# A change to a kernel

A Trainium2 kernel in raw Bass. Each change is traced through the code before it is run; then its result is given, and at the end why.

## The inputs

The reference program's inputs, by name, type and shape:

~~~text
x: float32 [50000, 256]
src: int32 [25000]
dst: int32 [25000]
edge_weight: float32 [25000]
L0_gnn_W1: float32 [256, 256]
L0_gnn_a_src1: float32 [4, 64]
L0_gnn_a_dst1: float32 [4, 64]
L0_gnn_b1: float32 [256]
L0_gnn_W2: float32 [256, 256]
L0_gnn_a_src2: float32 [4, 64]
L0_gnn_a_dst2: float32 [4, 64]
L0_gnn_b2: float32 [256]
L1_gnn_Wq: float32 [256, 256]
L1_gnn_Wk: float32 [256, 256]
L1_gnn_Wv: float32 [256, 256]
L2_gnn_W: float32 [256, 256]
L2_gnn_b: float32 [256]
L2_gnn_mag_w: float32 [1, 256]
L2_gnn_mag_b: float32 [1]
L2_gnn_attn_w: float32 [1, 512]
L3_gnn_W6: float32 [256, 256]
L3_gnn_b6: float32 [256]
L3_gnn_W7: float32 [256, 256]
L3_gnn_b7: float32 [256]
L3_gnn_Wp: float32 [256, 256]
L3_gnn_bp: float32 [256]
~~~

## The kernel

This version passes the check below. Parts that the changes do not touch are left out, as marked.

~~~python
import concourse.bass as bass
from concourse import mybir
from contextlib import ExitStack
F32 = mybir.dt.float32
I32 = mybir.dt.int32
ALU = mybir.AluOpType
ACT = mybir.ActivationFunctionType
AX = mybir.AxisListType
P = 128
D = 256
KB = D // P
UNROLL = 2
G = 4
CH = 7
# ... lines 15 to 19 left out
def hold(eng, sem, value, passed):
    base = 0
    if type(sem) is Running:
        sem, base = sem.sem, sem.base
    if type(value) is int:
        if value > 0:
            eng.wait_ge(sem, base + value)
    else:
        eng.wait_ge(sem, value + base)
        eng.sem_inc(passed, 1)
class Running:
    def __init__(self, sem):
        self.sem, self.base = sem, 0
class At:
    def __init__(self, n, turn, s):
        self.n, self.turn, self.s = n, turn, s
    def back(self, lag):
        return At(self.n - lag, self.turn + (self.s - lag) // UNROLL, (self.s - lag) % UNROLL)
# ... lines 38 to 43 left out
    def alive(self, count):
        return type(self.n) is not int or 0 <= self.n < count
def pipeline(eng, count, depth, body):
    lo = -(-(depth + 2) // UNROLL) * UNROLL
    turns = (count - 1 - lo) // UNROLL
    if turns < 1:
        lo, turns = 0, 0
    for n in range(lo):
        body(At(n, n // UNROLL, n % UNROLL))
    if turns:
        with eng.Fori(0, turns) as k:
            for s in range(UNROLL):
                body(At(k * UNROLL + (lo + s), k + lo // UNROLL, s))
    for n in range(lo + turns * UNROLL, count + depth):
        body(At(n, n // UNROLL, n % UNROLL))
# ... lines 59 to 61 left out
class Chain:
    def __init__(self, eng, sem):
        self.eng, self.sem, self.n = eng, sem, 0
# ... lines 65 to 83 left out
    V = nc.vector
# ... lines 85 to 103 left out
    V = nc.vector
# ... lines 105 to 123 left out
    V = nc.vector
# ... lines 125 to 136 left out
    V = nc.vector
# ... lines 138 to 148 left out
def gnn_program(nc, x, src, dst, edge_weight, W1, a_src1, a_dst1, b1, W2, a_src2, a_dst2, b2,
                Wq, Wk, Wv, WL, bL, mag_w, mag_b, attn_w, W6, b6, W7, b7, Wp, bp, out):
    N, E = x.shape[0], src.shape[0]
    NC = -(-E // (P * CH))
    T = NC * CH
    EP = T * P
# ... lines 155 to 157 left out
    OOB = N + 4096
    NG = T // G
    U = -(-N // (G * P))
    UPART = (N - (U - 1) * G * P) // G
    NCOL = G * U
    assert CQ <= P and NCOL <= 512 and N % G == 0 and T % G == 0
    def dram(name, shape):
        return nc.dram_tensor(name, shape, F32, kind="Internal").ap()
    F1 = dram("F1", (N, F1W))
    F2 = dram("F2", (N + EP, F2W))
# ... lines 168 to 174 stand in the diff
    DSTF = dram("DSTF", (T, P))
    CONT = dram("CONT", (T, P))
    ctx = ExitStack()
    with ctx:
        def sb(name, shape, dt=F32, on=ctx):
            return on.enter_context(nc.sbuf_tensor(name, shape, dt))
        ident = sb("ident", [P, P])
        last_row = sb("last_row", [P, P])
# ... lines 183 to 189 stand in the diff
        w_self = sb("w_self", [P, T, HQ])
        w1 = sb("w1", [P, KB, F2W])
# ... lines 192 to 203 left out
        rbp = sb("rbp", [P, D])
        gcn_const = sb("gcn_const", [P, D])
# ... lines 206 to 212 stand in the diff
        scattered_out = running("scattered")
        placed = ctx.enter_context(nc.semaphore("placed"))
# ... lines 215 to 231 left out
            def sb(self, name, shape, dt=F32):
                return sb(name + self.tag, shape, dt, self.st)
            def ps(self, name, shape, dt=F32):
                return self.st.enter_context(nc.psum_tensor(name + self.tag, shape, dt))
# ... lines 236 to 243 left out
        with Phase() as ph:
# ... lines 245 to 255 left out
            ps_t = ph.ps("ps_t", [P, 512])
# ... lines 257 to 262 left out
            with nc.Block() as block:
                def load_rows(eng, to, flat, n):
                    full, count = n // P, 0
# ... lines 266 to 271 left out
                    if n % P:
                        q = full % P
                        eng.dma_start(to[q:q + 1, full // P, 0:n % P],
                                      flat[full * P:n].rearrange("(a n) -> a n", a=1)).then_inc(s_ids, 16)
# ... lines 276 to 320 left out
                def _(pool):
# ... lines 322 to 332 left out
                    nc.gpsimd.affine_select(out=ident[:, :], in_=ident[:, :], compare_op=ALU.not_equal, fill=1.0,
                                            base=0, pattern=[[-1, P]], channel_multiplier=1).then_inc(s_id, 1)
# ... lines 335 to 372 left out
                def _(dve):
# ... lines 374 to 394 left out
                    dve.wait_ge(s_pe, 6)
# ... lines 396 to 403 stand in the diff
                    link(V.tensor_copy(relu_bt[:, :, :].rearrange("p a b -> p (a b)"), ps_t[:, 0:D]))
                    dve.sem_inc(s_v, 1)
                    dve.wait_ge(s_pe, 9)
                    link(V.tensor_tensor(gcn_const[:, :], ps_t[:, 256:512], rbp[:, :], ALU.add))
                    for w, a, b in ((w1, av[0], av[1]), (w2, av[2], av[3])):
                        for off, vec in ((D, a), (D + 4, b)):
                            for k in range(KB):
                                link(V.tensor_tensor(prod[:, k, :], w[:, k, 0:D], vec[:, :], ALU.mult))
                                link(V.tensor_reduce(w[:, k, off:off + 4],
                                                     prod[:, k, :].rearrange("p (h c) -> p h c", h=4),
                                                     axis=AX.X, op=ALU.add))
# ... lines 415 to 444 left out
        with Phase() as ph:
# ... lines 446 to 455 left out
            own_row = ph.sb("own_row", [NP_, NJ, PW], I32)
            edge_row = ph.sb("edge_row", [P, T, PW], I32)
# ... lines 458 to 460 left out
            t7_out = ph.sem("t7_out")
# ... lines 462 to 479 stand in the diff
                        .then_inc(s_iota, 1)
                    nc.gpsimd.iota(own_row[:, :, :], [[1, NJ], [0, PW]], base=0, channel_multiplier=NJ)\
                        .then_inc(s_iota, 1)
                    nc.gpsimd.iota(edge_row[:, :, :], [[P, T], [0, PW]], base=N, channel_multiplier=1)\
                        .then_inc(s_iota, 1)
                    bound = pool.to_reg(N - 1)
                    pool.wait_ge(s_iota, 3)
                    pool.wait_ge(place_out, 16)
                    for t in range(T):
                        nc.gpsimd.indirect_dma_start(
                            out=PLACE, in_=edge_row[:, t, :], in_offset=None,
# ... lines 491 to 494 left out
                def _(dve):
# ... lines 496 to 508 left out
                    def group(at):
                        hold(dve, hots_used, at.n - 1, ph.passed["dve"])
                        for t in range(G):
                            col = bass.ds(at.n * G + t, 1)
# ... lines 513 to 534 left out
        with Phase() as ph:
            xin = ph.sb("xin", [P, 2, G, D])
            xb = ph.sb("xb", [P, 2, G, D])
            x1 = ph.sb("x1", [P, 2, G, D])
# ... lines 539 to 547 left out
            sq = ph.sb("sq", [P, G, D])
            ho = ph.sb("ho", [P, 2, G, F2W])
            x3o = ph.sb("x3o", [P, 2, G, D])
            oo = ph.sb("oo", [P, 2, G, D])
# ... lines 552 to 554 left out
            rt, nm = ph.sb("rt", [P, 2, 3 * G]), ph.sb("nm", [P, 2, 2 * G])
            n2, em, th = ph.sb("n2", [P, G]), ph.sb("em", [P, G]), ph.sb("th", [P, G])
# ... lines 557 to 562 stand in the diff
            f1_out, f2_out, h2_out = ph.slots("f1_out", 2), ph.slots("f2_out", 2), ph.slots("h2_out", 2)
# ... lines 564 to 570 stand in the diff
                np_ = UPART if at.n == U - 1 else P
                return (table[at.n * G * P:at.n * G * P + G * np_, :].rearrange("(p r) w -> p (r w)", r=G), np_)
# ... lines 573 to 579 left out
            READ = {"b": s["f2_h"], "a": s["f1_h"], "c": s["hr_h"]}
# ... lines 581 to 593 left out
            with nc.Block() as block:
                @block.sync
                def _(sp):
                    ps = ph.passed["sp"]
                    def unit(at):
# ... lines 599 to 619 left out
                        if j.alive(U):
                            view, np_ = rows_of(HL, j)
                            hold(sp, s["ho"], j.n + 1, ps)
                            sp.dma_start(view, flat(ho, j.slot, np_)).then_inc(hl_out[j.slot], 16)
                            view, np_ = rows_of(X3, j)
                            hold(sp, s["x3"], j.n + 1, ps)
                            sp.dma_start(view, flat(x3o, j.slot, np_)).then_inc(x3_out[j.slot], 16)
                            view, np_ = rows_of(out, j)
                            hold(sp, s["oo"], j.n + 1, ps)
                            sp.dma_start(view, flat(oo, j.slot, np_)).then_inc(o_out[j.slot], 16)
                    pipeline(sp, U, 4, unit)
                    for group in (f1_out, f2_out, h2_out, hl_out, x3_out, o_out):
                        for k in range(2):
                            sp.wait_ge(group[k], 16 * ((U + 1 - k) // 2))
                @block.gpsimd
# ... lines 635 to 640 stand in the diff
                    cells = PLACE.rearrange("n (w a) -> (n w) a", a=1)
                    share = -(-T // U)
                    def find_places(n):
                        for t in range(n * share, min((n + 1) * share, T)):
                            for k in range(2):
                                nc.gpsimd.indirect_dma_start(
                                    out=place[:, t, k:k + 1], out_offset=None, in_=cells,
                                    in_offset=bass.IndirectOffsetOnAxis(ap=place_ix[:, t, k:k + 1], axis=0),
                                    bounds_check=bound, oob_is_err=False).then_inc(place_in, 16)
                    def unit(at):
                        j = at.back(4)
                        if j.alive(U):
                            hold(pool, s["x3"], j.n + 1, pp)
                            hold(pool, o_out[j.slot], 16 * j.use, pp)
                            nc.gpsimd.tensor_tensor(oo[:, j.slot, :, :], x3o[:, j.slot, :, :],
                                                    wide(gcn_const, D, G), ALU.add).then_inc(s["oo"], 1)
# ... lines 657 to 665 left out
                        if b.alive(U):
# ... lines 667 to 674 left out
                            last.then_inc(s["x1"], 1)
# ... lines 676 to 720 left out
                def _(act):
                    pa = ph.passed["act"]
                    act.wait_ge(s["pad"], 1)
                    nc.scalar.activation(warm[:, :], warm[:, :], ACT.Exp).then_inc(s["warm"], 1)
                    act.wait_ge(s["warm"], 1)
# ... lines 726 to 730 left out
                    def copy_f2(b, q):
                        hold(act, s["mmb_h"], b.n * 2 + (q + 1), pa)
                        nc.scalar.activation(f2o[:, b.slot, 2 * q:2 * q + 2, :], mm[PAIR["b", q]][:, :, 0:F2W],
                                             ACT.Copy).then_inc(s["f2_h"], 1)
                    def unit(at):
# ... lines 736 to 741 left out
                        if d.alive(U):
# ... lines 743 to 746 left out
                            nc.scalar.activation(em[:, :], em[:, :], ACT.Exp, scale=-1.0).then_inc(s["sq"], 1)
# ... lines 748 to 758 left out
                        for r in range(G):
                            if a.alive(U):
                                relu = nc.scalar.activation(h1[:, r, :], xin[:, a.slot, r, :], ACT.Relu,
                                                            bias=nm[:, at.slot, r:r + 1],
                                                            scale=rt[:, at.slot, r:r + 1])
                                if r % 2:
                                    relu.then_inc(s["h1_h"], 1)
                            if d.alive(U) and r == 1:
                                hold(act, s["unc"], d.n + 1, pa)
                                nc.scalar.activation(th[:, :], unc[:, :], ACT.Tanh).then_inc(s["tanh"], 1)
# ... lines 769 to 772 left out
                        if c.alive(U):
                            hold(act, h2_out[c.slot], 16 * c.use, pa)
                            for r in range(G):
                                last = nc.scalar.activation(h2[:, c.slot, r, :], x1[:, c.slot, r, :], ACT.Relu,
                                                            bias=nm[:, at.slot, G + r:G + r + 1],
                                                            scale=rt[:, at.slot, G + r:G + r + 1])
                            last.then_inc(s["h2"], 1)
                        if a.alive(U):
                            hold(act, f1_out[a.slot], 16 * a.use, pa)
                            hold(act, s["zm"], a.n - 1, pa)
                            for q in range(2):
                                hold(act, s["mma_h"], a.n * 2 + (q + 1), pa)
                                nc.scalar.activation(f1o[:, a.slot, 2 * q:2 * q + 2, 0:F2W],
                                                     mm[PAIR["a", q]][:, :, 0:F2W], ACT.Copy)\
                                    .then_inc(s["f1_h"], 1)
                        if c.alive(U):
                            copy_turned(at, "c", c, 2)
                        if d.alive(U):
                            hold(act, hl_out[d.slot], 16 * d.use, pa)
                            for r in range(G):
                                last = nc.scalar.activation(ho[:, d.slot, r, :], hr[:, r, :], ACT.Copy,
                                                            scale=fac[:, r:r + 1])
                            last.then_inc(s["ho"], 1)
                    pipeline(act, U, 3, unit)
                @block.vector
                def _(dve):
# ... lines 799 to 808 left out
                    def unit(at):
# ... lines 810 to 824 left out
                        if d.alive(U):
                            hold(dve, s["ho"], d.n, pv)
                            for q in range(2):
                                hold(dve, s["mmc_h"], d.n * 2 + (q + 1), pv)
                                V.tensor_tensor(hr[:, 2 * q:2 * q + 2, :], mm[PAIR["c", q]][:, :, 0:F2W],
                                                wide(rbl, F2W, 2), ALU.add).then_inc(s["hr_h"], 1)
                            hold(dve, s["hr_h"], d.n * 2 + 2, pv)
                            V.tensor_scalar(em[:, :], hr[:, :, 258], -87.0, None, ALU.max).then_inc(s["em"], 1)
# ... lines 833 to 840 left out
                        if a.alive(U) or c.alive(U):
                            V.scalar_tensor_tensor(nm[:, at.slot, :], mean[:, :], -0.5, rsq[:, 0:2 * G],
                                                   ALU.mult, ALU.mult).then_inc(s["stats"], 1)
                        steps = magnitude(nc, link, fac[:, :], em[:, :], rsq[:, 2 * G:3 * G], un[:, :], unc[:, :],
                                          n2[:, :])
                        if d.alive(U):
                            take(steps)
                            dve.sem_inc(s["unc"], 1)
# ... lines 849 to 853 left out
                            for r in range(G):
                                last = V.scalar_tensor_tensor(x3o[:, d.slot, r, :], hr[:, r, 0:D], ga[:, r:r + 1],
                                                              x1[:, d.slot, r, :], ALU.mult, ALU.add)
                            last.then_inc(s["x3"], 1)
                        if at.back(-1).alive(U):
                            x_stats(at.back(-1))
                        if b.alive(U):
                            hold(dve, s["x1"], b.n + 1, pv)
                            for r in range(G):
                                V.bn_stats(st[:, G + r, :], x1[:, b.slot, r, :])
                    pipeline(dve, U, 3, unit)
                    dve.wait_ge(place_in, 32 * T)
# ... lines 866 to 871 stand in the diff
            raw_s = sb(f"raw_s{Phase.count}", [P, T, width], on=gathered)
            raw_d = sb(f"raw_d{Phase.count}", [P, T, width], on=gathered)
            with Phase() as ph:
                got = ph.sb("got", [P, 2, CH, 2, width])
                got_in, taken = gathered_in[0], ph.sem("taken")
                view = table.rearrange("n (q w) -> (n q) w", w=width)
                with nc.Block() as block:
                    @block.gpsimd
                    def _(pool):
                        pp = ph.passed["pool"]
                        bound = pool.to_reg(table.shape[0] * piece - 1)
                        def chunk(at):
                            sl = at.slot
                            hold(pool, taken, at.n - 1, pp)
                            for r in range(CH):
                                tile = at.n * CH + r
                                for k, col in ((0, col_src), (1, col_dst)):
                                    nc.gpsimd.indirect_dma_start(
                                        out=got[:, sl, r, k, :], out_offset=None, in_=view,
                                        in_offset=bass.IndirectOffsetOnAxis(ap=index[:, tile, col:col + 1], axis=0),
# ... lines 892 to 906 left out
            with Phase() as ph:
# ... lines 908 to 926 left out
                with nc.Block() as block:
# ... lines 928 to 949 left out
                    def _(dve):
# ... lines 951 to 1004 left out
                        link(V.tensor_reduce(both_mx[:, :], eq[:, :, :].rearrange("p (k m) q -> p k (m q)", k=2),
                                             axis=AX.X, op=ALU.max))
# ... lines 1007 to 1023 left out
        class EdgePass(Phase):
            def __init__(self, width, gathers, table, scatters=False):
                self.width, self.gathers, self.out, self.scatters = width, gathers, table, scatters
            def __enter__(self):
# ... lines 1028 to 1035 left out
                self.warm = self.sb("warm", [P, 1])
# ... lines 1037 to 1040 left out
                self.done = {k: self.sem(k) for k in ("msg", "acc", "rows", "used", "put", "start",
                                                      "warm", "ch")}
                return self
            def step(self, *names):
                for k in names:
                    self.done[k] = self.sem(k)
            def start_pool(self, pool):
# ... lines 1048 to 1050 left out
                nc.gpsimd.memset(self.warm[:, :], 0.0).then_inc(self.done["start"], 1)
                pool.wait_ge(self.done["start"], 1)
            def start_act(self, act):
                act.wait_ge(self.done["start"], 1)
                nc.scalar.activation(self.warm[:, :], self.warm[:, :], ACT.Exp).then_inc(self.done["warm"], 1)
                act.wait_ge(self.done["warm"], 1)
            def control(self, sp, at):
                ps = self.passed["sp"]
                if type(at.n) is int and at.n == 0:
                    sp.wait_ge(self.done["start"], 1)
# ... lines 1061 to 1067 left out
            def gather(self, pool, at, k, bound, free, count):
                pp, (table, col) = self.passed["pool"], self.gathers[k]
                hold(pool, free, count, pp)
                for t in range(G):
                    tile = at.n * G + t
                    nc.gpsimd.indirect_dma_start(
                        out=self.got[k][:, at.slot, t, :], out_offset=None, in_=table,
                        in_offset=bass.IndirectOffsetOnAxis(ap=index[:, tile, col:col + 1], axis=0),
# ... lines 1076 to 1106 left out
            def select(self, dve, at):
                hold(dve, self.ctl_in[at.slot], 32 * (at.use + 1), self.passed["dve"])
                nc.vector.tensor_tensor(self.sel[:, at.slot, :, :],
                                        self.drow[:, at.slot, :].rearrange("p (t q) -> p t q", t=G),
                                        dst_col[:, bass.ds(at.n * G, G)].unsqueeze(2).to_broadcast([P, G, P]),
                                        ALU.is_equal).then_inc(self.done["msg"], 1)
            def accumulate(self, pe, at, t):
# ... lines 1114 to 1119 left out
                acc = self.acc[t % 2][:, 0:self.width]
# ... lines 1121 to 1125 left out
                nc.tensor.matmul(acc, self.carry[:, sl, t * P:(t + 1) * P], before, start=False,
                                 stop=True).then_inc(d["acc"], 1)
# ... lines 1128 to 1271 left out
        with EdgePass(D + HQ, [(F2, 7), (x, 1)], H2) as ph:
# ... lines 1273 to 1276 left out
            x1 = ph.sb("x1", [P, 2, G, D])
# ... lines 1278 to 1280 left out
            rt, nm = ph.sb("rt", [P, 2, G]), ph.sb("nm", [P, 2, G])
            fe_in, x1_out = ph.slots("fe_in", 2), ph.slots("x1_out", 2)
            with nc.Block() as block:
# ... lines 1284 to 1295 left out
                def _(sp):
                    ps = ph.passed["sp"]
                    def group(at):
# ... lines 1299 to 1304 left out
                        if j.alive(NG):
                            hold(sp, d["x1"], j.n + 1, ps)
                            sp.dma_start(edge_rows(XE1, j), x1[:, j.slot, :, :]).then_inc(x1_out[j.slot], 16)
# ... lines 1308 to 1315 left out
                def _(dve):
# ... lines 1317 to 1319 left out
                    def group(at):
# ... lines 1321 to 1324 left out
                        if b.alive(NG):
# ... lines 1326 to 1333 left out
                            V.tensor_tensor(x1[:, sl, :, :], o[:, :, :], ph.got[1][:, sl, :, :], ALU.add)\
                                .then_inc(d["x1"], 1)
# ... lines 1336 to 1342 left out
                            V.scalar_tensor_tensor(nm[:, sl, :], mean[:, :], -0.5, rt[:, sl, :],
                                                   ALU.mult, ALU.mult).then_inc(d["stats"], 1)
# ... lines 1345 to 1371 left out
        with EdgePass(D + NH, [(H2, 7), (H2, 8)], HL) as ph:
# ... lines 1373 to 1388 left out
            sq = ph.sb("sq", [P, G, D])
            em, n2, fac = ph.sb("em", [P, G]), ph.sb("n2", [P, G]), ph.sb("fac", [P, G])
            st, mean, dm = ph.sb("st", [P, G, 6]), ph.sb("mean", [P, G]), ph.sb("dm", [P, G])
            var, ra = ph.sb("var", [P, 2 * G]), ph.sb("ra", [P, 2 * G])
            rt, nm = ph.sb("rt", [P, 2, 2 * G]), ph.sb("nm", [P, 2, G])
# ... lines 1394 to 1399 left out
            with nc.Block() as block:
# ... lines 1401 to 1430 left out
                def _(pe):
                    pp = ph.passed["pe"]
                    def group(at):
# ... lines 1434 to 1437 left out
                        for t in range(G):
                            n = at.n * G + t
                            if at.alive(NG):
                                hold(pe, d["ht"], n, pp)
                                turn(nc, ph.got[0][:, at.slot, t, :], tp[:, 0:2, :])
                                turn(nc, ph.got[1][:, at.slot, t, :], tp[:, 2:4, :]).then_inc(d["tp"], 1)
# ... lines 1444 to 1462 left out
                def _(dve):
# ... lines 1464 to 1467 left out
                    def group(at):
# ... lines 1469 to 1478 left out
                        if f.alive(NG):
# ... lines 1480 to 1482 left out
                            V.tensor_scalar(em[:, :], hr[:, :, 258], -87.0, None, ALU.max).then_inc(d["hr"], 1)
# ... lines 1484 to 1516 left out
                        if v.alive(NG):
                            V.scalar_tensor_tensor(nm[:, v.slot, :], mean[:, :], -0.5, rsq[:, 0:G],
                                                   ALU.mult, ALU.mult).then_inc(d["stats"], 1)
# ... lines 1520 to 1528 left out
                def _(act):
                    pa = ph.passed["act"]
                    ph.start_act(act)
                    def group(at):
# ... lines 1533 to 1537 left out
                        for t in range(G):
# ... lines 1539 to 1563 left out
                            if f.alive(NG) and t == 0:
# ... lines 1565 to 1569 left out
                                last.then_inc(d["sq"], 1)
                            if v.alive(NG) and t == 2:
                                hold(act, d["stats"], v.n + 1, pa)
                                hold(act, d["tp3"], v.n * G - G, pa)
                                for r in range(G):
                                    last = nc.scalar.activation(h[:, v.slot, r, :], x2[:, v.slot, r, :], ACT.Relu,
                                                                bias=nm[:, v.slot, r:r + 1], scale=rt[:, v.slot, r:r + 1])
# ... lines 1577 to 1579 left out
        with EdgePass(D + 2, [(HL, 7)], X3) as ph:
# ... lines 1581 to 1585 left out
            sq = ph.sb("sq", [P, G, D])
            den, n2, th = ph.sb("den", [P, G]), ph.sb("n2", [P, 2, G]), ph.sb("th", [P, G])
            var, ra, rt = ph.sb("var", [P, G]), ph.sb("ra", [P, G]), ph.sb("rt", [P, G])
            un, unc = ph.sb("un", [P, G]), ph.sb("unc", [P, G])
            ga, gb, gc = ph.sb("ga", [P, G]), ph.sb("gb", [P, G]), ph.sb("gc", [P, G])
            he_in, xe_in = ph.slots("he_in", 2), ph.slots("xe_in", 2)
            with nc.Block() as block:
# ... lines 1593 to 1617 left out
                def _(dve):
# ... lines 1619 to 1621 left out
                    def group(at):
# ... lines 1623 to 1632 left out
                        if c.alive(NG):
# ... lines 1634 to 1637 left out
                            V.tensor_scalar(unc[:, :], un[:, :], 1e-15, None, ALU.max).then_inc(d["unc"], 1)
# ... lines 1639 to 1668 left out
                def _(act):
                    pa = ph.passed["act"]
                    ph.start_act(act)
                    def group(at):
# ... lines 1673 to 1675 left out
                        for t in range(G):
                            if at.alive(NG):
                                ph.take_rows(act, at, t)
                            if c.alive(NG) and t == 0:
                                hold(act, d["unc"], c.n + 1, pa)
                                nc.scalar.activation(th[:, :], unc[:, :], ACT.Tanh).then_inc(d["tanh"], 1)
                        if b.alive(NG):
                            hold(act, d["hc"], b.n + 1, pa)
                            hold(act, d["sq"], b.n, pa)
                            hold(act, d["unc"], b.n - 1, pa)
                            for t in range(G):
                                last = nc.scalar.activation(sq[:, t, :], hc[:, b.slot, t, :], ACT.Square,
                                                            accum_out=n2[:, b.slot, t:t + 1])
# ... lines 1689 to 1696 stand in the diff
                self.sel = self.sb("sel", [P, 2, G, P])
                self.mask = self.sb("mask", [P, 2, G, P])
# ... lines 1699 to 1705 stand in the diff
                self.done = {k: self.sem(k) for k in ("start", "sel", "acc", "agg", "put")}
                return self
            def step(self, *names):
                for k in names:
                    self.done[k] = self.sem(k)
            def control(self, sp, at):
                hold(sp, self.done["sel"], at.n - 1, self.passed["sp"])
                sp.dma_start(self.drow[:, at.slot, :], DSTF[bass.ds(at.n * G, G), :].rearrange("t p -> (t p)")
                             .partition_broadcast(P)).then_inc(self.ctl_in[at.slot], 16)
            def gather(self, pool, at, bound, free, count):
                hold(pool, free, count, self.passed["pool"])
                for t in range(G):
# ... lines 1718 to 1724 stand in the diff
            def select(self, dve, at):
                pv, sl, V = self.passed["dve"], at.slot, nc.vector
                hold(dve, self.ctl_in[sl], 16 * (at.use + 1), pv)
                hold(dve, self.done["acc"], at.n * G - G, pv)
                hold(dve, self.done["agg"], at.n * G - G, pv)
                drow = self.drow[:, sl, :].rearrange("p (t q) -> p t q", t=G)
                for t in range(G):
                    col = bass.ds(at.n * G + t, 1)
                    V.tensor_scalar(self.sel[:, sl, t, :], drow[:, t, :], dst_col[:, col], norm[:, col],
                                    ALU.is_equal, ALU.mult)
                V.tensor_tensor(self.mask[:, sl, :, :], drow,
                                dst_before[:, bass.ds(at.n * G, G)].unsqueeze(2).to_broadcast([P, G, P]),
                                ALU.is_equal).then_inc(self.done["sel"], 1)
            def accumulate(self, pe, at, t, values):
# ... lines 1739 to 1759 stand in the diff
                hold(eng, self.put_out[at.slot], each * at.use, passed)
            def __exit__(self, *err):
                for pair in (self.got_in, self.put_out) if self.scatters else (self.got_in,):
# ... lines 1763 to 1769 stand in the diff
            zt = ph.sb("zt", [P, 2, KB, G * P])
            st, mean, dm = ph.sb("st", [P, G, 6]), ph.sb("mean", [P, G]), ph.sb("dm", [P, G])
            var, ra = ph.sb("var", [P, G]), ph.sb("ra", [P, G])
            rt, nm = ph.sb("rt", [P, 2, G]), ph.sb("nm", [P, 2, G])
            m6 = [ph.ps(f"m6{k}", [P, G * P]) for k in range(KB)]
            m7 = [ph.ps(f"m7{k}", [P, 2, D]) for k in range(2)]
            with nc.Block() as block:
                @block.gpsimd
                def _(pool):
                    nc.gpsimd.memset(ph.agg[:, :, :, :], 0.0).then_inc(d["start"], 1)
                    bound = pool.to_reg(ph.table.shape[0] - 1)
                    def group(at):
                        ph.gather(pool, at, bound, d["h"], at.n - 1)
                    unrolled(pool, NG, 0, group)
# ... lines 1784 to 1796 stand in the diff
                def _(dve):
                    link = Chain(dve, d["ch"])
                    pv = ph.passed["dve"]
                    V = nc.vector
# ... lines 1801 to 1813 stand in the diff
                            hold(dve, d["h"], at.n - 1, pv)
                            for t in range(G):
                                last = V.bn_stats(st[:, t, :], ph.got[:, sl, t, :])
                            link(last)
                            take(layernorm_stats(nc, link, st, mean[:, :], dm[:, :], var[:, :]))
# ... lines 1819 to 1830 stand in the diff
                                    hold(pe, d["h"], b.n + 1, pp)
                                ph.accumulate(pe, b, t, h)
                            if c.alive(NG):
                                o, k = divmod(t, KB)
                                if t == 0:
                                    hold(pe, d["agg"], (c.n + 1) * G, pp)
                                if k == 0:
                                    hold(pe, d["zt"], c.n * KB + (o - 1), pp)
                                last = nc.tensor.matmul(m6[o][:, :], w6[:, k, o * P:(o + 1) * P],
                                                        ph.agg[:, c.slot, k, :], start=(k == 0), stop=(k == KB - 1))
                                if k == KB - 1:
                                    last.then_inc(d["m6"], 1)
                            if e.alive(NG):
                                if t == 0:
                                    hold(pe, d["zt"], (e.n + 1) * KB, pp)
                                if t % 2 == 0:
                                    hold(pe, d["put"], e.n * 2 + (t // 2 - 1), pp)
# ... lines 1848 to 1859 stand in the diff
                            ph.free_put(act, e, pa)
                        for o in range(KB):
                            if c.alive(NG):
                                hold(act, d["m6"], c.n * KB + (o + 1), pa)
                                nc.scalar.activation(zt[:, c.slot, o, :], m6[o][:, :], ACT.Relu,
                                                     bias=b6_col[:, o:o + 1]).then_inc(d["zt"], 1)
                            if e.alive(NG):
# ... lines 1867 to 1882 stand in the diff
            xb = ph.sb("xb", [P, G, D])
            yt = ph.sb("yt", [P, 2, KB, G * P])
            mm = [ph.ps(f"mm{k}", [P, 2, D]) for k in range(2)]
            e_in = ph.slots("e_in", 2)
            with nc.Block() as block:
                @block.gpsimd
                def _(pool):
                    nc.gpsimd.memset(ph.agg[:, :, :, :], 0.0).then_inc(d["start"], 1)
                    bound = pool.to_reg(ph.table.shape[0] - 1)
                    last_node = pool.to_reg(N - 1)
# ... lines 1893 to 1910 left out
                def _(sp):
                    def group(at):
# ... lines 1913 to 1915 left out
                        if c.alive(NG):
                            hold(sp, d["xb"], c.n - 1, ph.passed["sp"])
                            sp.dma_start(xe[:, c.slot, :, :], edge_rows(X3, c)).then_inc(e_in[c.slot], 16)
# ... lines 1919 to 1965 left out
                def _(act):
                    pa = ph.passed["act"]
                    def group(at):
# ... lines 1969 to 1971 left out
                        for o in range(KB):
                            nc.scalar.activation(yt[:, c.slot, o, :], ph.agg[:, c.slot, o, :], ACT.Relu,
                                                 bias=b7_col[:, o:o + 1]).then_inc(d["yt"], 1)
# ... lines 1975 to 1994 left out
~~~

## The check

Each version is built for the chip and then run in the instruction-level simulator with its race detector on. The run must end, and the outputs must be finite and agree with the reference within bounds. A version can fail by a data race, a semaphore race, a deadlock, NaN or inf, wrong values, a read of memory that it has not written, or a refusal by the build. The simulator fills memory that was never written with NaN and refuses most reads of bytes that still belong to an earlier tile. The race detector takes semaphore waits and drains, with what follows from them, as order. Queue order serves between TensorE's matmuls and transposes, except in the row-tile case below; on another engine it does not order a compute instruction's write after an earlier compute instruction's read, whatever the distance. It also counts as data races, when nothing orders them, two engines on one PSUM bank and 32-partition quadrant, reads included; two matmuls from different row tiles of one tiling mode into one bank and quadrant; and two Pool instructions in which different Q7 cores both read or both write the same 16 partitions, the cores being counted from each operand's start partition. A wait on an engine's compute instruction covers its earlier compute instructions. Most reads of SBUF or PSUM bytes last written under another tensor's name are refused, padding included.

## Change 1, to the kernel above

~~~diff
--- before.py
+++ after.py
@@ -168,7 +168,7 @@
     H2 = dram("H2", (N + EP, D))
     HL = dram("HL", (N + EP, F2W))
     X3 = dram("X3", (N + EP, D))
-    T7 = dram("T7", (N + EP, D))
+    T7 = dram("T7", (P + EP, D))
     XE1 = dram("XE1", (EP, D))
     XE2 = dram("XE2", (EP, D))
     PLACE = nc.dram_tensor("PLACE", (N, PW), I32, kind="Internal").ap()
@@ -183,7 +183,7 @@
         dst_col = sb("dst_col", [P, T])
         ew = sb("ew", [P, T])
         norm = sb("norm", [P, T])
-        index = sb("index", [P, T, 9], I32)
+        index = sb("index", [P, T, 10], I32)
         place_ix = sb("place_ix", [P, T, 2], I32)
         place = sb("place", [P, T, 2], I32)
         w_edge = sb("w_edge", [P, T, HQ])
@@ -206,7 +206,7 @@
         b6_col = sb("b6_col", [P, KB])
         b7_col = sb("b7_col", [P, KB])
         dst_before = sb("dst_before", [P, T])
-        t7_const = sb("t7_const", [P, 4, D])
+        t7_const = sb("t7_const", [P, D])
         def running(name):
             return [Running(ctx.enter_context(nc.semaphore(f"{name}{i}"))) for i in range(2)]
         gathered_in = [running("gathered_a"), running("gathered_b")]
@@ -396,8 +396,7 @@
                     link(V.tensor_copy(relu_bt[:, :, :].rearrange("p a b -> p (a b)"), ps_t[:, 0:D]))
                     dve.sem_inc(s_v, 1)
                     dve.wait_ge(s_pe, 7)
-                    for r in range(4):
-                        link(V.tensor_copy(t7_const[:, r, :], ps_t[:, 256:512]))
+                    link(V.tensor_copy(t7_const[:, :], ps_t[:, 256:512]))
                     link(V.tensor_scalar(relu_b[:, :], rb7[:, :], 0.0, None, ALU.max))
                     dve.sem_inc(s_v, 1)
                     dve.wait_ge(s_pe, 8)
@@ -462,18 +461,11 @@
             with nc.Block() as block:
                 @block.sync
                 def _(sp):
-                    full = N // (G * P)
-                    rest = N - full * G * P
                     sp.wait_ge(s_iota, 3)
                     sp.dma_start(PLACE.rearrange("(p j) w -> p (j w)", p=NP_),
                                  own_row[:, :, :].rearrange("p j w -> p (j w)")).then_inc(place_out, 16)
-                    with sp.Fori(0, full) as k:
-                        sp.dma_start(T7[bass.ds(k * (G * P), G * P), :].rearrange("(p r) w -> p (r w)", r=G),
-                                     t7_const[:, :, :].rearrange("p r w -> p (r w)")).then_inc(t7_out, 16)
-                    if rest:
-                        sp.dma_start(T7[full * G * P:N, :].rearrange("(p r) w -> p (r w)", r=G),
-                                     t7_const[0:rest // G, :, :].rearrange("p r w -> p (r w)")).then_inc(t7_out, 16)
-                    sp.wait_ge(t7_out, 16 * (full + (1 if rest else 0)))
+                    sp.dma_start(T7[0:P, :], t7_const[:, :]).then_inc(t7_out, 16)
+                    sp.wait_ge(t7_out, 16)
                 @block.gpsimd
                 def _(pool):
                     nc.gpsimd.iota(iota_i[:, :], [[1, iota_i.shape[1]]], base=0, channel_multiplier=0)\
@@ -557,6 +549,7 @@
             fac, un, unc = ph.sb("fac", [P, G]), ph.sb("un", [P, G]), ph.sb("unc", [P, G])
             ga, gb, gc = ph.sb("ga", [P, G]), ph.sb("gb", [P, G]), ph.sb("gc", [P, G])
             warm = ph.sb("warm", [P, 1])
+            low_i, low_f = ph.sb("low_i", [P, 1], I32), ph.sb("low_f", [P, 1])
             tp = [ph.ps(f"tp{k}", [P, 4, P]) for k in range(2)]
             mm = [ph.ps(f"mm{k}", [P, 2, 512]) for k in range(3)]
             x_in = ph.slots("x_in", 2)
@@ -564,7 +557,7 @@
             hl_out, x3_out, o_out = ph.slots("hl_out", 2), ph.slots("x3_out", 2), ph.slots("o_out", 2)
             s = {k: ph.sem(k) for k in (
                 "ch", "xb", "deg", "stats", "h1_h", "h2", "zm", "exp", "g", "tp_h", "t_h", "mma_h", "mmb_h", "mmc_h",
-                "f1_h", "f2_h", "hr_h", "em", "sq", "x1", "unc", "tanh", "x3", "ho", "oo", "warm", "pad")}
+                "f1_h", "f2_h", "hr_h", "em", "sq", "x1", "unc", "tanh", "x3", "ho", "oo", "warm", "pad", "low")}
             def rows_of(table, at):
                 if type(at.n) is not int:
                     return table[bass.ds(at.n * (G * P), G * P), :].rearrange("(p r) w -> p (r w)", r=G), P
@@ -635,6 +628,7 @@
                 def _(pool):
                     pp = ph.passed["pool"]
                     nc.gpsimd.memset(f1o[:, :, :, :], 0.0)
+                    nc.gpsimd.iota(low_i[:, :], [[1, 1]], base=N - P, channel_multiplier=1)
                     nc.gpsimd.memset(warm[:, :], 0.0).then_inc(s["pad"], 1)
                     pool.wait_ge(s["pad"], 1)
                     bound = pool.to_reg(N * PW - 1)
@@ -866,6 +860,10 @@
                     for k in range(2):
                         V.tensor_copy(index[:, :, 7 + k], place[:, :, k])
                         V.tensor_scalar(index[:, :, 5 + k], place[:, :, k], 33.0, 32.0, ALU.mult, ALU.add)
+                    dve.wait_ge(s["pad"], 1)
+                    V.tensor_copy(low_f[:, :], low_i[:, :]).then_inc(s["low"], 1)
+                    dve.wait_ge(s["low"], 1)
+                    V.tensor_scalar(index[:, :, 9], place[:, :, 0], low_f[:, 0:1], float(P - N), ALU.max, ALU.add)
         deg_stack.close()
         def softmax_weights(table, piece, width, col_src, col_dst, scores, first=False):
             gathered = ExitStack()
@@ -1689,8 +1687,8 @@
                             last.then_inc(d["sq"], 1)
                     pipeline(act, NG, 2, group)
         class TurnedPass(Phase):
-            def __init__(self, table, out, scatters=False):
-                self.table, self.out, self.scatters = table, out, scatters
+            def __init__(self, table, col, out, scatters=False):
+                self.table, self.col, self.out, self.scatters = table, col, out, scatters
             def __enter__(self):
                 Phase.__enter__(self)
                 self.drow = self.sb("drow", [P, 2, G * P])
@@ -1699,7 +1697,7 @@
                 self.agg = self.sb("agg", [P, 2, KB, G * P])
                 self.got = self.sb("got", [P, 2, G, D])
                 self.put = self.sb("put", [P, 2, G, D])
-                self.acc = [self.ps(f"acc{k}", [P, KB, 256]) for k in range(2)]
+                self.acc = [self.ps(f"acc{k}", [P, G, KB, P]) for k in range(2)]
                 self.got_in = gathered_in[0]
                 self.put_out = scattered_out if self.scatters else self.slots("put_out", 2)
                 self.ctl_in = self.slots("ctl_in", 2)
@@ -1718,7 +1716,7 @@
                     tile = at.n * G + t
                     nc.gpsimd.indirect_dma_start(
                         out=self.got[:, at.slot, t, :], out_offset=None, in_=self.table,
-                        in_offset=bass.IndirectOffsetOnAxis(ap=index[:, tile, 7:8], axis=0),
+                        in_offset=bass.IndirectOffsetOnAxis(ap=index[:, tile, self.col:self.col + 1], axis=0),
                         bounds_check=bound, oob_is_err=False).then_inc(self.got_in[at.slot].sem, 16)
             def gathered(self, eng, at, passed):
                 hold(eng, self.got_in[at.slot], 16 * G * (at.use + 1), passed)
@@ -1739,21 +1737,22 @@
                 pp, sl, tile = self.passed["pe"], at.slot, at.n * G + t
                 if t == 0:
                     hold(pe, self.done["sel"], at.n + 1, pp)
-                hold(pe, self.done["agg"], tile - 1, pp)
+                    hold(pe, self.done["agg"], at.n * G - G, pp)
                 for k in range(KB):
-                    last = nc.tensor.matmul(self.acc[t % 2][:, k, 0:P], values[:, sl, t, k * P:(k + 1) * P],
+                    last = nc.tensor.matmul(self.acc[sl][:, t, k, :], values[:, sl, t, k * P:(k + 1) * P],
                                             self.sel[:, sl, t, :], start=True, stop=True)
                 last.then_inc(self.done["acc"], 1)
             def carry_on(self, dve, at, t):
                 pv, sl, tile = self.passed["dve"], at.slot, at.n * G + t
-                hold(dve, self.done["acc"], tile + 1, pv)
+                if t % 2 == 0:
+                    hold(dve, self.done["acc"], at.n * G + (t + 2), pv)
                 hold(dve, self.done["agg"], tile, pv)
                 for k in range(KB):
                     before = (self.agg[:, sl, k, t * P - 1:t * P] if t else
                               self.agg[:, 1 - sl, k, G * P - 1:G * P])
                     last = nc.vector.scalar_tensor_tensor(self.agg[:, sl, k, t * P:(t + 1) * P],
                                                           self.mask[:, sl, t, :], before,
-                                                          self.acc[t % 2][:, k, 0:P], ALU.mult, ALU.add)
+                                                          self.acc[sl][:, t, k, :], ALU.mult, ALU.add)
                 last.then_inc(self.done["agg"], 1)
             def free_put(self, eng, at, passed):
                 each = 16 * G if self.scatters else 16
@@ -1763,7 +1762,7 @@
                     for k in range(2):
                         pair[k].base += 16 * G * ((NG + 1 - k) // 2)
                 return Phase.__exit__(self, *err)
-        with TurnedPass(X3, T7) as ph:
+        with TurnedPass(X3, 7, T7) as ph:
             ph.step("stats", "h", "m6", "zt", "m7", "ch")
             d = ph.done
             h = ph.sb("h", [P, 2, G, D])
@@ -1784,13 +1783,13 @@
                 @block.sync
                 def _(sp):
                     def group(at):
-                        j = at.back(4)
+                        j = at.back(5)
                         if at.alive(NG):
                             ph.control(sp, at)
                         if j.alive(NG):
                             hold(sp, d["put"], (j.n + 1) * 2, ph.passed["sp"])
                             sp.dma_start(edge_rows(T7, j), ph.put[:, j.slot, :, :]).then_inc(ph.put_out[j.slot], 16)
-                    pipeline(sp, NG, 4, group)
+                    pipeline(sp, NG, 5, group)
                     for k in range(2):
                         sp.wait_ge(ph.put_out[k], 16 * ((NG + 1 - k) // 2))
                 @block.vector
@@ -1801,13 +1800,7 @@
                     dve.wait_ge(d["start"], 1)
                     def group(at):
                         link.restart()
-                        b = at.back(1)
-                        if at.alive(NG):
-                            ph.select(dve, at)
-                        if b.alive(NG):
-                            hold(dve, d["m6"], b.n * KB - KB, pv)
-                            for t in range(G):
-                                ph.carry_on(dve, b, t)
+                        b = at.back(2)
                         if at.alive(NG):
                             sl = at.slot
                             ph.gathered(dve, at, pv)
@@ -1819,12 +1812,18 @@
                             take(rsqrt(nc, link, rt[:, sl, :], var[:, :], ra[:, :]))
                             V.scalar_tensor_tensor(nm[:, sl, :], mean[:, :], -0.5, rt[:, sl, :],
                                                    ALU.mult, ALU.mult).then_inc(d["stats"], 1)
-                    pipeline(dve, NG, 1, group)
+                        if b.alive(NG):
+                            hold(dve, d["m6"], b.n * KB - KB, pv)
+                            for t in range(G):
+                                ph.carry_on(dve, b, t)
+                        if at.alive(NG):
+                            ph.select(dve, at)
+                    pipeline(dve, NG, 2, group)
                 @block.tensor
                 def _(pe):
                     pp = ph.passed["pe"]
                     def group(at):
-                        b, c, e = at.back(1), at.back(2), at.back(3)
+                        b, c, e = at.back(1), at.back(3), at.back(4)
                         for t in range(G):
                             if b.alive(NG):
                                 if t == 0:
@@ -1848,12 +1847,20 @@
                                 last = product(m7[t // 2][:, t % 2, :], zt[:, e.slot, :, t * P:(t + 1) * P], w7)
                                 if t % 2:
                                     last.then_inc(d["m7"], 1)
-                    pipeline(pe, NG, 3, group)
+                    pipeline(pe, NG, 4, group)
                 @block.scalar
                 def _(act):
                     pa = ph.passed["act"]
                     def group(at):
-                        c, e = at.back(2), at.back(3)
+                        c, e = at.back(3), at.back(4)
+                        if at.alive(NG):
+                            sl = at.slot
+                            hold(act, d["stats"], at.n + 1, pa)
+                            hold(act, d["acc"], at.n * G - G, pa)
+                            for r in range(G):
+                                last = nc.scalar.activation(h[:, sl, r, :], ph.got[:, sl, r, :], ACT.Relu,
+                                                            bias=nm[:, sl, r:r + 1], scale=rt[:, sl, r:r + 1])
+                            last.then_inc(d["h"], 1)
                         if c.alive(NG):
                             hold(act, d["m7"], c.n * 2 - 2, pa)
                         if e.alive(NG):
@@ -1867,16 +1874,8 @@
                                 hold(act, d["m7"], e.n * 2 + (o + 1), pa)
                                 nc.scalar.activation(ph.put[:, e.slot, 2 * o:2 * o + 2, :], m7[o][:, :, :],
                                                      ACT.Copy).then_inc(d["put"], 1)
-                        if at.alive(NG):
-                            sl = at.slot
-                            hold(act, d["stats"], at.n + 1, pa)
-                            hold(act, d["acc"], at.n * G - G, pa)
-                            for r in range(G):
-                                last = nc.scalar.activation(h[:, sl, r, :], ph.got[:, sl, r, :], ACT.Relu,
-                                                            bias=nm[:, sl, r:r + 1], scale=rt[:, sl, r:r + 1])
-                            last.then_inc(d["h"], 1)
-                    pipeline(act, NG, 3, group)
-        with TurnedPass(T7, out, scatters=True) as ph:
+                    pipeline(act, NG, 4, group)
+        with TurnedPass(T7, 9, out, scatters=True) as ph:
             ph.step("yt", "mm", "xb")
             d = ph.done
             xe = ph.sb("xe", [P, 2, G, D])
~~~

### Trace

1. The diff in order.
- `T7`: rows go from `N + EP` to `P + EP`.
- `index`: gains column 9. `t7_const` becomes `[P, D]`, filled by one copy from `ps_t[:, 256:512]`.
- SP: one DMA `T7[0:P, :]`, with `t7_out` awaited at 16.
- Node phase: new `low_i`, `low_f` and semaphore `low`; an iota on Pool; a copy and a `tensor_scalar` into `index[:, :, 9]` on DVE.
- `TurnedPass`: a `col` argument; `acc` goes from `[P, KB, 256]` picked by `t % 2` to `[P, G, KB, P]` picked by `sl`; the PE `agg` wait and the DVE `acc` wait change.
- First turned pass: lags of SP 5, DVE `b` 2, PE and ACT `c` 3 and `e` 4; `select` moves last on DVE, the `h` block first on ACT.
- The second pass gathers `T7` by column 9.

2. Column 9. `low_i[p] = N - P + p`, and the index is `max(place, low) + P - N`. A node's own row is below N. It gives p when `place <= low`, otherwise `place - N + P`, which is in 0..127. All those rows hold `t7_const`, written by the DMA that `sp.wait_ge(t7_out, 16)` closes. An edge row `N + e` gives `P + e`, at most `P + EP - 1`, equal to `bound = ph.table.shape[0] - 1`.

Order: the iota precedes the `memset` that increments `pad`, a wait on a compute instruction covers the engine's earlier compute instructions, and DVE waits `pad >= 1`. `low >= 1` separates the copy from the pointer read. `place` is covered by `dve.wait_ge(place_in, 32 * T)`. The operands are SBUF with an fp32 pointer scalar, and the values lie far below 2^24.

3. Where the edge rows of `T7` land. SP writes `edge_rows(T7, j)`, a line the diff keeps. The definition of `edge_rows` is left out. It serves `XE1` (EP rows, offset 0) and `X3` (N + EP rows, offset N). An offset taken from the table's shape gives P here; a fixed N would overrun `T7`. The printed lines do not decide this.

4. PSUM space. `acc[k]` is 4·2·128·4 = 4096 B, two banks, so four in all. `m6` is 2 × 2048 B and `m7` is 2 × 2048 B, four banks. The total is 16384 B, exactly 8 banks. The second pass prints `acc` 4 plus `mm` 2, which is 6; no other PSUM tile is printed there. Each matmul writes `acc[sl][:, t, k, :]`, 512 B at byte t·1024 + k·512, inside one bank. Tiles t = 0, 1 lie in bank 0 and t = 2, 3 in bank 1.

`start=True` clears bits over the bank and leaves data alone, by the Trainium skill, "PSUM — Partial Sum Buffer". Nothing accumulates here, so the neighbours survive.

5. Can PE and DVE meet on one `acc` bank? At t = 0 DVE waits `acc >= 4n + 2`: tiles 0 and 1 are complete, and PE may still write bank 1 only. At t = 2 it waits `acc >= 4n + 4`. For reuse, PE at t = 0 waits `agg >= 4n - 4`, the count reached after group n − 2, the last reader of that slot. For n = 2 this is 4, for n = 7 it is 24, and for n = NG − 1 it is 4·NG − 8. Groups 0 and 1 need no wait. Group n + 1 writes the other tensor. Both directions are closed by these holds, and the same methods serve the second pass.

6. DVE order at step n: stats(n), `carry_on`(n − 2), `select`(n). `select`(n) writes `mask[:, sl]`, which `carry_on`(n − 2) has just read on the same engine. `hold(dve, self.done["agg"], at.n * G - G, pv)` waits for exactly those increments. `sel[:, sl]` was read by the matmuls of n − 2, covered by `acc >= 4n - 4`. `carry_on`(b) reads `mask` from `select`(b); its wait on `acc` follows PE's wait `sel >= b + 1`.

`agg[:, sl]` is rewritten after `m6 >= 2b - 2`, the end of `m6` for group b − 2. Its last column was also read as `before` by group b − 1 at t = 0, and `hold(agg, tile)` orders that.

`bn_stats` into `st` at step n follows `hold(h, n - 1)`. The readers of `st`, `mean`, `var` and `ra` at step n − 1 end in the `stats` increment. The last `carry_on` before step n and `select`(n − 1) wait on `acc >= 4(n-1) - 4`, which reaches back only to `h`(n − 3) and `stats`(n − 3). That is short, so the gather wait is tested next: gather(n) waits `h >= n - 1`, giving `stats`(n − 2), still one short.

7. The gap in step 6 exists in the old order too, so it has to be resolved in the links. Only the `nm` instruction's read of `mean` remains, and `mean` is rewritten at step n after `link(last)` on the later `bn_stats`. A wait on that instruction covers the earlier ones on DVE. The reorder removes nothing from this chain.

8. Deadlock, by global step.
- PE step m: `acc`(m − 1) needs `h`(m − 1), `sel`(m − 1) and `agg`(m − 3), all from DVE or ACT step m − 1. `m6`(m − 3) needs `agg >= 4(m - 2)`, from DVE step m − 1.
- DVE step n: `m6`(n − 4) and `acc`(n − 2) come from PE step n − 1; `h`(n − 2) from ACT step n − 2; `ctl_in`(n) needs `sel >= n - 1`.
- ACT step a: `stats`(a) comes first in DVE step a; `acc`(a − 2) from PE step a − 1. `m7 >= 2c - 2` is `m7`(a − 5), from PE step a − 1. `zt`(a − 3) and `put`(a − 4) need PE step a.
- PE's `m7`(m − 4) needs `zt`(m − 4) from ACT step m − 1 and `put >= 2e - 1` or `2e` from ACT step m − 1. `m6` at o = 1 needs `zt >= 2c`, also from ACT step m − 1.
- `free_put`(e) at ACT step e + 4 needs SP's write of e − 2, issued at SP step e + 3. It sits behind `control`(e + 3), which needs `select`(e + 1).
Every need points to an earlier step or earlier in the same step. The depths 5, 2, 4, 4 equal the largest lags, so group NG − 1 drains, and `lo` (8, 4, 6, 6) keeps all lagged groups alive inside `Fori`.

9. ACT's moved `h` block. It keeps `stats >= n + 1` and `acc >= 4n - 4`, the latter freeing `h[:, sl]`. `rt` and `nm` of the slot are rewritten only after `h >= n - 1`. `zt[:, c.slot]` is still freed by the `m7` hold.

10. Weighing. No fault follows from the printed lines. The riskiest new access is DVE reading `acc[sl]` while PE fills the same tensor, closed by `hold(dve, self.done["acc"], at.n * G + (t + 2), pv)` and `hold(pe, self.done["agg"], at.n * G - G, pp)`. PSUM fits exactly. The open points are `edge_rows` and the engine loops of the second pass, both left out. The forecast is a pass.

Verdict before the run: it passes the check (chance of passing: 72 in 100).

### Result

The version passed the check. It also gave the right result on a Trainium2 chip.

## Why change 1 passed

A near version failed with a data race:

~~~text
PsumBankConflict: PSUM bank conflict (core 0): DVE READ(acc0_14) and the earlier PE WRITE(acc0_14) both use PSUM bank 0, partitions 0-31, and nothing orders them: the earlier instruction is PE instruction #9893 and engine DVE is only synchronized with PE instructions through #9891.
Prior Instruction I-17393 :  PE Matmult out=[dt.float32@acc0_14_set+384:[[1024, 128], [1, 128]]] in=[dt.float32@sel_14_set+128:[[1024, 128], [1, 128]], dt.float32@h_14_set+384:[[2048, 128], [1, 128]]] start_tensor_calc=True stop_tensor_calc=True tile_size=(128, 128) tile_position=(0, 0)  update:S[acc_14]++1
[cut]
~~~

From that version to this one:

~~~diff
--- before.py
+++ after.py
@@ -1745,5 +1745,6 @@
             def carry_on(self, dve, at, t):
                 pv, sl, tile = self.passed["dve"], at.slot, at.n * G + t
-                hold(dve, self.done["acc"], tile + 1, pv)
+                if t % 2 == 0:
+                    hold(dve, self.done["acc"], at.n * G + (t + 2), pv)
                 hold(dve, self.done["agg"], tile, pv)
                 for k in range(KB):
~~~

The tightest spot is the new `acc` layout `[P, G, KB, P]`. It puts two tiles in each 2 KiB bank: t = 0, 1 in the first and t = 2, 3 in the second. The Trainium skill, "PSUM — Partial Sum Buffer", states the deciding rule: two engines on one bank and quadrant collide even at different addresses.

`if t % 2 == 0: hold(dve, self.done["acc"], at.n * G + (t + 2), pv)` makes DVE wait for both tiles of a bank before it reads either.

The near version kept `hold(dve, self.done["acc"], tile + 1, pv)`. That line also stands in the original kernel, where `acc[t % 2]` gave neighbouring tiles separate banks. With the new layout, DVE reads tile 0 after `acc >= 1`, while tile 1 shares bank 0.

The message fits. The write is `acc0_14_set+384`, which is t = 1, k = 1 (256 + 128 elements), and it carries `S[acc_14]++1`. DVE is synchronized through #9891 and the write is #9893, two matmuls later, one tile's worth. The shown part of the message does not print the DVE instruction. `carry_on` holds the only printed DVE read of `acc`, and a wait that ends at tile 0's last matmul is its wait at t = 0.

Reuse of a slot is closed by `hold(pe, self.done["agg"], at.n * G - G, pp)`. The near version on a chip: not run.

The trace in hindsight. The forecast was right. Step 5 decided it, on the bank layout of step 4: `acc >= 4n + 2` at t = 0 is the line the near version lacked.

Step 8 holds, including this part: "`put >= 2e - 1` or `2e` from ACT step m − 1". With e = m − 4, `put >= 2e` is the second put of group e − 1, at ACT step m − 1. `2e - 1` is its first put, in the same step, so the value stands. Step 7 is false in saying that the gap of step 6 exists in the old order too: there `carry_on`(n − 1) stood before `bn_stats` of step n, and its wait on `acc` followed `h`(n − 1) and `stats`(n − 1). Step 6 also overstated the gap in the new order: from n = 3 on, `select`(n − 1) waits on `agg` from `carry_on`(n − 3), a DVE instruction issued after the `stats` increment of step n − 1, and that wait covers it. Only n = 1 and n = 2 rest on `link`.

Step 3 left `edge_rows` open; the pass shows that it fits the smaller `T7`. Step 7 rested on the left-out body of `link`. The second pass's left-out loops are settled for this run.

To carry over. When a PSUM tensor is reshaped so that several tiles share a 2 KiB bank, map each tile to its bank. Then check that the reader's wait covers every matmul into that bank that TensorE does not itself hold until after the read, not only the matmul for the tile being read.
